# A change to a kernel

A Trainium2 kernel in raw Bass. Each change is traced through the code before it is run; then its result is given, and at the end why.

## The inputs

From the reference program:

~~~python
kernel_name = 'mk_cond_resid_d2_seqx_r4_488e15'
~~~

The reference program's inputs, by name, type and shape:

~~~text
x: float32 [4, 512, 256]
cond_1024: float32 [4, 256]
L0_cond_base_up: float32 [256, 256]
L0_cond_base_down: float32 [256, 256]
L0_cond_ln_gamma: float32 [256]
L0_cond_ln_beta: float32 [256]
L0_cond_W1: float32 [256, 256]
L0_cond_bias1: float32 [256]
L0_cond_W2: float32 [256, 8192]
L0_cond_bias2: float32 [8192]
L1_cond_Wx: float32 [256, 256]
L1_cond_Wh: float32 [256, 256]
L1_cond_b: float32 [256]
~~~

## The kernel

This version passes the check below. Parts that the changes do not touch are left out, as marked.

~~~python
from contextlib import ExitStack
import concourse.bass as bass
from concourse import mybir
F32 = mybir.dt.float32
BF16 = mybir.dt.bfloat16
ALU = mybir.AluOpType
ACT = mybir.ActivationFunctionType
AX = mybir.AxisListType
P = 128
RANK = 8
LN_EPS = 1e-5
TS = 16
PAIR = 2 * TS
NPART = 3
def adaptive_lowrank_then_recurrence(nc, x, cond, base_up, base_down, ln_gamma, ln_beta, W1, bias1, W2,
                                     bias2, Wx, Wh, b_rnn, out):
    B, T, D = x.shape
    K2 = D // P
    NTYPE = 4
    A1, B1, A2, B2 = range(NTYPE)
    Q = B * RANK
    WCOL = D * RANK
    CH = 512
    NCH = WCOL // CH
    HC = CH // 2
    NTT = T // P
    NTILE = T // TS
# ... lines 28 to 34 stand in the diff
    T1 = P - T0
    WARM = 16
    assert B * PAIR == P
    assert Q == 32 and K2 == 2 and D == 256 and T == 512 and NCH == 4
    with ExitStack() as ctx:
        def sb(name, shape, dt=F32):
            return ctx.enter_context(nc.sbuf_tensor(name, shape, dt))
        def sem(name):
            return ctx.enter_context(nc.semaphore(name))
        bank = [ctx.enter_context(nc.psum_tensor(f"bank{i}", [P, 512], F32)) for i in range(8)]
        cond_sb = sb("cond_sb", [B, D])
# ... lines 46 to 53 stand in the diff
        down_sb = sb("down_sb", [P, K2, D])
        wx_sb = sb("wx_sb", [P, K2, D])
        wh_sb = sb("wh_sb", [P, K2, D])
        b_rows = sb("b_rows", [NPART, D])
        zeros = sb("zeros", [P, P])
        ident = sb("ident", [P, P])
        sel3 = sb("sel3", [P, P // RANK, RANK])
        rmask = sb("rmask", [P, RANK])
        bmask = sb("bmask", [P, B])
        qmask = sb("qmask", [P, NCH])
        quadrant = sb("quadrant", [NCH, NCH, Q])
        ones = sb("ones", [P, TC // 2], BF16)
        stats = sb("stats", [B, 6])
        mv = sb("mv", [B, 2])
        std = sb("std", [B, 1])
        rstd = sb("rstd", [B, 1])
        cn = sb("cn", [B, D])
        eps_sb = sb("eps_sb", [B, 1])
        cT = sb("cT", [P, K2, B])
# ... lines 73 to 79 stand in the diff
        a1d = sb("a1d", [P, D])
        a2m = sb("a2m", [P, B, D])
        b1m = sb("b1m", [P, B, D])
        upT = sb("upT", [P, K2, D])
        wd = sb("wd", [P, B, K2, D])
        wu = sb("wu", [P, B, K2, D])
        xT = sb("xT", [P, K2, B, T])
# ... lines 87 to 91 left out
        x2T = sb("x2T", [P, K2, T * B])
        whp = [sb(f"whp{i}", [P, K2, D], BF16) for i in range(NPART)]
        wxp = [sb(f"wxp{i}", [P, K2, D], BF16) for i in range(NPART)]
        wres = sb("wres", [P, 2, K2, D])
        b_part = sb("b_part", [NPART, 2, D], BF16)
        b_res = sb("b_res", [NPART, 2, D])
        b3 = sb("b3", [NPART, NPART, D])
        b3h = sb("b3h", [P, D], BF16)
        xp = [sb(f"xp{i}", [P, K2, TC], BF16) for i in range(NPART)]
        x_res = sb("x_res", [P, K2, TC])
        h_ring = w2_sb[:, :, A2:].rearrange("p k j n -> p k (j n)")[:, :, 0:RING * W].rearrange(
# ... lines 103 to 105 left out
        l_ring = sb("l_ring", [P, K2, 2, W], BF16)
        y_sb = sb("y_sb", [P, K2, B, PAIR])
        o_sb = sb("o_sb", [P, D])
        h_hi = h_ring.bitcast(BF16).rearrange("p k s (b w) -> p k s b w", w=2)[:, :, :, :, 1]
        h_start_hi = h_start[:].bitcast(BF16).rearrange("p k (b w) -> p k b w", w=2)[:, :, :, 1]
        r_hi = r_ring[:].bitcast(BF16).rearrange("p k s (b w) -> p k s b w", w=2)[:, :, :, :, 1]
# ... lines 112 to 117 stand in the diff
        ld_up = sem("ld_up")
        ld_w2 = [[[sem(f"ld_w2_{j}_{c}_{k}") for k in range(K2)] for c in range(2)] for j in range(NTYPE)]
        ld_b = sem("ld_b")
        ld_wx = sem("ld_wx")
        ld_wh = sem("ld_wh")
        const_ready = sem("const_ready")
# ... lines 124 to 128 left out
        cn_ready = sem("cn_ready")
        condT_ready = sem("condT_ready")
        cT_psum = sem("cT_psum")
        cT_ready = sem("cT_ready")
        hpre_ready = sem("hpre_ready")
        g_ready = sem("g_ready")
        grep_ready = sem("grep_ready")
        tr_ready = sem("tr_ready")
        tr_moved = sem("tr_moved")
        upT_psum = sem("upT_psum")
        upT_ready = sem("upT_ready")
        w_ready = [sem(f"w_ready{j}") for j in range(NTYPE)]
        fac_ready = [sem(f"fac_ready{j}") for j in range(NTYPE)]
        b2d_ready = sem("b2d_ready")
        a1d_ready = sem("a1d_ready")
        a2_rows = sem("a2_rows")
        b1_rows = sem("b1_rows")
        a2T_psum = sem("a2T_psum")
        a2T_ready = sem("a2T_ready")
        b1T_psum = sem("b1T_psum")
        b1T_ready = sem("b1T_ready")
# ... lines 150 to 152 left out
        v0_ready = sem("v0_ready")
# ... lines 154 to 159 left out
        x2_first = sem("x2_first")
        x2_next = sem("x2_next")
        x2_rest = sem("x2_rest")
        a2m_ready = sem("a2m_ready")
        b1m_ready = sem("b1m_ready")
# ... lines 165 to 180 left out
        h_ready = sem("h_ready")
        r_ready = sem("r_ready")
        l_ready = sem("l_ready")
        z_ready = sem("z_ready")
        y_ready = sem("y_ready")
        yT_ready = sem("yT_ready")
# ... lines 187 to 197 stand in the diff
            return h_start[:, k] if pair == 0 and s == 0 else h_ring[:, k, slot(pair, s - 1)]
        def state_hi_before(pair, s, k):
# ... lines 200 to 206 stand in the diff
        MOVE = (4, 5, 8, 9, 10)
        INPUTS = (11, 11, 0, 11, 10, 9)
        LOW_DOWN, LOW_UP, MID, UP = range(4)
        def job(tile, j):
            n = NJ * tile + j - FIRST_J
            if not 0 <= n < NFILL:
# ... lines 213 to 221 left out
        def zbank(p, q, m):
            return bank[4 * p + 2 * q + m]
        def job_out(tile, j):
            return bank[4 * (1 - tile % 2) + 1 + j % 3][:, P:P + D]
        def rows_out(tile):
            return bank[4 * (1 - tile % 2) + 3][:, 2 * P:4 * P]
        def over_pairs(body):
            for pair in range(NPAIR):
                body(pair, pair == 0, pair == NPAIR - 1)
        @block.sync
        def _(sp):
            w2v = W2.rearrange("(k p) (j n) -> k p j n", p=P, j=NTYPE)
            def load_x(n):
                sp.dma_start(x_sb[:, :, n], x[:, P * n:P * (n + 1)].rearrange("b p d -> p b d")).then_inc(ld_x[n], 16)
# ... lines 236 to 244 stand in the diff
            load_w2(A2)
# ... lines 246 to 268 stand in the diff
            nc.gpsimd.memset(ones[:], 1.0).then_inc(const_ready, 1)
            nc.gpsimd.memset(b3h[:], 0.0).then_inc(pool_step, 1)
            nc.gpsimd.memset(eps_sb[:], LN_EPS).then_inc(const_ready, 1)
            pool.wait_ge(pool_step, 2)
            nc.gpsimd.affine_select(out=ident[:], in_=zeros[:], compare_op=ALU.not_equal, fill=1.0, base=0,
                                    pattern=[[-1, P]], channel_multiplier=1).then_inc(const_ready, 1)
            nc.gpsimd.affine_select(out=sel3[:].rearrange("p q r -> p (q r)"), in_=zeros[:],
                                    compare_op=ALU.not_equal, fill=1.0, base=0,
                                    pattern=[[-RANK, P // RANK], [-1, RANK]],
                                    channel_multiplier=1).then_inc(const_ready, 1)
            pool.wait_ge(const_ready, 4)
            nc.gpsimd.tensor_copy(quadrant[:], ident[0:NCH, 0:NCH].unsqueeze(2).broadcast_to(
                [NCH, NCH, Q])).then_inc(quadrant_ready, 1)
            count = [2]
            def then_wait(ins):
                count[0] += 1
                ins.then_inc(pool_step, 1)
                pool.wait_ge(pool_step, count[0])
            def parts(src, dst):
                then_wait(nc.gpsimd.tensor_copy(dst[0][:], src[:]))
                then_wait(nc.gpsimd.tensor_tensor(wres[:, 0], src[:], dst[0][:], ALU.subtract))
                then_wait(nc.gpsimd.tensor_copy(dst[1][:], wres[:, 0]))
                then_wait(nc.gpsimd.tensor_tensor(wres[:, 1], wres[:, 0], dst[1][:], ALU.subtract))
                return nc.gpsimd.tensor_copy(dst[2][:], wres[:, 1])
# ... lines 293 to 300 left out
            row = ident[0:NPART, 0:NPART]
            then_wait(nc.gpsimd.tensor_scalar(b3[:, 0], b_part[:, 0], row[:, 0:1], None, ALU.mult))
            then_wait(nc.gpsimd.tensor_scalar(b3[:, 1], b_part[:, 1], row[:, 1:2], None, ALU.mult))
            then_wait(nc.gpsimd.tensor_scalar(b3[:, 2], b_res[:, 1], row[:, 2:3], None, ALU.mult))
            then_wait(nc.gpsimd.tensor_tensor(b3[:, 0], b3[:, 0], b3[:, 1], ALU.add))
            nc.gpsimd.tensor_tensor(b3h[0:NPART], b3[:, 0], b3[:, 2], ALU.add).then_inc(bp_ready, 1)
            pool.wait_ge(ld_wh, 16)
            parts(wh_sb, whp).then_inc(whp_ready, 1)
            pool.wait_ge(w_ready[B2], 2)
            nc.gpsimd.memset(h_ring[:, :, :, B:W], 0.0).then_inc(pad_ready, 1)
            pool.wait_ge(whp_ready, 1)
            pool.wait_ge(ld_wx, 16)
            parts(wx_sb, wxp).then_inc(wxp_ready, 1)
        @block.scalar
        def _(act):
# ... lines 316 to 325 stand in the diff
            nc.scalar.preload_act_table(ACT.Gelu)
            act.wait_ge(condT_ready, 1)
            for m in range(K2):
                nc.scalar.copy(h_start[:, m, 0:B], bank[7][:, B * m:B * (m + 1)]).then_inc(h_ready, 1)
            for k in range(K2):
# ... lines 331 to 344 stand in the diff
                act.wait_ge(mid_psum, m + 1)
                nc.scalar.activation(mid0[:, m].rearrange("p b t -> p (b t)"), bank[4 + m][:], ACT.Gelu).then_inc(
                    mid_ready, 1)
            act.wait_ge(a2_rows, 1)
# ... lines 349 to 356 stand in the diff
            def x_part1(col0):
                nc.scalar.copy(xp[0][:], x2T[:, :, bass.ds(col0, TC)]).then_inc(xp1_ready, 1)
            def x_part2(tile_no):
                act.wait_ge(xr_ready, tile_no)
                nc.scalar.copy(xp[1][:], x_res[:]).then_inc(xp2_ready, 1)
# ... lines 362 to 372 stand in the diff
            def fill_rows(tile):
                n, b = unit_of(tile)
                act.wait_ge(rows_psum, tile + 1)
                nc.scalar.copy(xT[:, :, b, P * n:P * (n + 1)],
                               rows_out(tile).rearrange("p (k t) -> p k t", k=K2)).then_inc(rows_moved, 1)
            def states(pair, first, last):
                for s in range(PAIR):
                    tile, i = 2 * pair + s // TS, s % TS
                    for m in range(K2):
                        act.wait_ge(z_ready, 2 * PAIR * pair + 2 * s + m + 1)
                        zt = zbank(s // TS, s % 2, m)[:, B * (s % TS // 2):B * (s % TS // 2 + 1)]
                        nc.scalar.activation(h_ring[:, m, slot(pair, s), 0:B], zt, ACT.Tanh).then_inc(h_ready, 1)
                    if not (last and s >= TS):
                        if i == 0:
# ... lines 387 to 390 left out
                            if (tile + 1) % (P // TS) == 0:
                                act.wait_ge(x2_fill, B * K2 * ((tile + 1) // (P // TS)))
                            if tile > 2:
                                act.wait_ge(y_ready, tile - 2)
                            x_part1((PAIR * pair + TS * (s // TS + 1)) * B)
                        if i == 1:
# ... lines 397 to 404 stand in the diff
                        fill_rows(tile)
                if last:
                    move_rows(pair)
            over_pairs(states)
        @block.vector
        def _(dve):
            steps = [0]
            def then_wait(ins):
                steps[0] += 1
                ins.then_inc(dve_step, 1)
# ... lines 415 to 420 left out
            then_wait(nc.vector.tensor_scalar(cn[:], cond_sb[:], mv[:, 0:1], rstd[:], ALU.subtract, ALU.mult))
            dve.wait_ge(ld_gb, 32)
            then_wait(nc.vector.tensor_tensor(cn[:], cn[:], gamma_sb[:], ALU.mult))
            nc.vector.tensor_tensor(cn[:], cn[:], beta_sb[:], ALU.add).then_inc(cn_ready, 1)
            dve.wait_ge(const_ready, 4)
            nc.vector.tensor_reduce(rmask[:], sel3[:].rearrange("p q r -> p r q"), AX.X, ALU.add)
            nc.vector.tensor_reduce(qmask[:], ident[:].rearrange("p (e q) -> p e q", q=Q), AX.X, ALU.add)
            then_wait(nc.vector.tensor_reduce(bmask[:], sel3[:].rearrange("p (j b) r -> p b j r", b=B), AX.XY,
# ... lines 429 to 435 stand in the diff
                dve.wait_ge(w_ready[j], c + 1)
                tmp = wmul[:, c].rearrange("p (d r) -> p d r", r=RANK)
# ... lines 438 to 452 stand in the diff
                    dve.wait_ge(h_ready, 2 * PAIR * pair + 2 * s + k + 1)
                    nc.vector.tensor_tensor(r_ring[:, k, q, 0:B], state_before(pair, s, k)[:, 0:B],
                                            state_hi_before(pair, s, k)[:, 0:B], ALU.subtract).then_inc(r_ready, 1)
                for k in range(K2):
                    dve.wait_ge(r_ready, 2 * PAIR * pair + 2 * s + k + 1)
                    nc.vector.tensor_tensor(l_ring[:, k, q, 0:B], r_ring[:, k, q, 0:B], r_hi[:, k, q, 0:B],
                                            ALU.subtract).then_inc(l_ready, 1)
# ... lines 460 to 488 stand in the diff
                make_x2(n, TS, T0).then_inc(x2_next, 1)
            def x_res1(tile_no, col0):
                dve.wait_ge(xp1_ready, tile_no)
                nc.vector.tensor_tensor(x_res[:], x2T[:, :, bass.ds(col0, TC)], xp[0][:],
                                        ALU.subtract).then_inc(xr_ready, 1)
            def x_part3(tile_no):
                dve.wait_ge(xp2_ready, tile_no)
                nc.vector.tensor_tensor(xp[2][:], x_res[:], xp[1][:], ALU.subtract).then_inc(xp3_ready, 1)
            def output_sum(p, col0, in_pair):
                if p == 0 and not (isinstance(in_pair, int) and in_pair == 0):
                    dve.wait_ge(yT_ready, K2 * in_pair)
                for k in range(K2):
                    last = nc.vector.tensor_tensor(
                        y_sb[:, k, :, TS * p:TS * (p + 1)],
                        x2T[:, k, bass.ds(col0, TC)].rearrange("p (t b) -> p b t", b=B),
                        h_ring[:, k, slot(in_pair, TS * p):slot(in_pair, TS * p) + TS, 0:B].rearrange("p t b -> p b t"), ALU.add)
                last.then_inc(y_ready, 1)
            def rest_of_first_quarter(i):
                if i in (3, 5):
                    n = {3: 1, 5: 0}[i]
                    dve.wait_ge(up_rest, 2 - n)
                    make_x2(n, T0, P).then_inc(x2_rest, 1)
            def move_low(tile, j, which, b, k):
                dve.wait_ge(low_psum, 4 * b + 2 * (which - LOW_DOWN) + k + 1)
                dst, base = (wd, down_sb) if which == LOW_DOWN else (wu, upT)
                nc.vector.tensor_tensor(dst[:, b, k], job_out(tile, j), base[:, k], ALU.add).then_inc(low_moved, 1)
            def fill_x2(tile, j, u, n):
                t, b = unit_of(u)
                dve.wait_ge(fup_psum, K2 * u + n + 1)
                nc.vector.scalar_tensor_tensor(
                    out=x2T[:, n].rearrange("p (t b) -> p b t", b=B)[:, b, P * t:P * (t + 1)],
                    in0=xT[:, n, b, P * t:P * (t + 1)], scalar=2.0, in1=job_out(tile, j)[:, 0:P], op0=ALU.mult,
                    op1=ALU.add).then_inc(x2_fill, 1)
            def residues(pair, first, last):
                for s in range(PAIR):
# ... lines 524 to 526 left out
                    if not (last and s >= TS):
                        if i == 1:
                            x_res1(tile + 1, (PAIR * pair + TS * (s // TS + 1)) * B)
                        if i == 2:
                            x_part3(tile + 1)
                    if s == SUMS and not first:
                        output_sum(1, (PAIR * pair - TS) * B, pair - 1)
                    if s == TS + SUMS:
                        output_sum(0, PAIR * pair * B, pair)
# ... lines 536 to 542 left out
                if last:
                    dve.wait_ge(h_ready, 2 * PAIR * (pair + 1) + 2)
                    output_sum(1, (PAIR * pair + TS) * B, pair)
            over_pairs(residues)
        @block.tensor
        def _(pe):
            zeros_h = zeros[:].bitcast(BF16)
            pe.wait_ge(pool_step, 1)
            def keep_busy(n):
                for _ in range(n):
                    nc.tensor.matmul(bank[0][:, 0:D], zeros_h[:, 0:P], zeros_h[:, 0:D], start=True, stop=True)
            keep_busy(WARM)
            pe.wait_ge(const_ready, 4)
            pe.wait_ge(ld_cond, 16)
            for k in range(K2):
                last = nc.tensor.transpose(bank[7][:, B * k:B * (k + 1)], cond_sb[:, P * k:P * (k + 1)],
                                           ident[0:B, 0:B])
            last.then_inc(condT_ready, 1)
# ... lines 561 to 567 stand in the diff
                for b in range(B):
                    last = nc.tensor.transpose(bank[6 - k][:, P * b:P * (b + 1)], x_sb[:, b, 0, P * k:P * (k + 1)],
                                               ident[:])
                last.then_inc(tr_ready, 1)
            def base_down_product(m, k):
                pe.wait_ge(tr_moved, k + 1)
                nc.tensor.matmul(columns(bank[4 + m][:]), down_sb[:, k, P * m:P * (m + 1)], xT[:, k, :, 0:P],
                                 start=(k == 0), stop=False, skip_group_check=True)
            def w_products(j, c):
                for k in range(K2):
                    pe.wait_ge(ld_w2[j][c][k], 16)
# ... lines 579 to 590 stand in the diff
                                               ident[:])
                last.then_inc(done, 1)
            def base_up_product(n, k):
                nc.tensor.matmul(bank[4 + n][:], upT[:, k, P * n:P * (n + 1)],
                                 mid0[:, k].rearrange("p b t -> p (b t)"), start=(k == 0), stop=False,
                                 skip_group_check=True)
            def v0_product(k):
                ins = nc.tensor.matmul(columns(bank[6][:, 0:B * T0]), b1T[:, k].rearrange("p e q -> p (e q)"),
                                       mid0[:, k, :, 0:T0], start=(k == 0), stop=(k == K2 - 1))
                if k == K2 - 1:
                    ins.then_inc(v0_psum, 1)
            def v1_product(h, k):
                ins = nc.tensor.matmul(bank[7][:, 2 * T1 * h:2 * T1 * (h + 1)].rearrange("p (b t) -> p b t", b=2),
                                       b1T[:, k].rearrange("p e q -> p (e q)"), mid0[:, k, 2 * h:2 * h + 2, T0:P],
                                       start=(k == 0), stop=(k == K2 - 1))
                if h == 1 and k == K2 - 1:
                    ins.then_inc(v1_psum, 1)
            def a1_first_product(n):
                nc.tensor.matmul(columns(bank[4 + n][:])[:, :, 0:T0], a1d[:, P * n:P * (n + 1)], v0_sb[:], start=False,
                                 stop=True, skip_group_check=True).then_inc(up_psum, 1)
            def a1_rest_product(n, h):
                if h == 0:
                    pe.wait_ge(x2_next, 2 - n)
                pe.wait_ge(v1_ready, 2 * h + 2)
                ins = nc.tensor.matmul(columns(bank[4 + n][:])[:, 2 * h:2 * h + 2, T0:P], a1d[:, P * n:P * (n + 1)],
                                       v1_sb[:, 2 * h:2 * h + 2], start=False, stop=True, skip_group_check=True)
                if h == 1:
                    ins.then_inc(up_rest, 1)
# ... lines 619 to 654 stand in the diff
                                        start=(k == 0), stop=(k == K2 - 1))
            last.then_inc(u_psum, 1)
            w_products(B2, 1)
            pe.wait_ge(ld_up, 16)
            for i in range(K2 * K2):
# ... lines 660 to 681 stand in the diff
                                 skip_group_check=True)
            def first_input_product(q, m, k):
                rhs = x2T[:, k, 0:TC].rearrange("p (t q b) -> p t q b", q=2, b=B)[:, :, q, :]
                return nc.tensor.matmul(zbank(0, q, m)[:, 0:TC // 2], wx_sb[:, k, P * m:P * (m + 1)], rhs, start=False,
                                        stop=False, skip_group_check=True)
            def input_product(p, n):
                q, m, i = n // 26, n // 13 % K2, n % 13
                zb = zbank(p, q, m)[:, 0:TC // 2]
                if i == 0:
                    bias_start(p, q, m)
                else:
                    k, (w, v) = (i - 1) // 6, PAIRS6[(i - 1) % 6]
                    rhs = xp[v][:, k].rearrange("p (t q b) -> p t q b", q=2, b=B)[:, :, q, :]
                    nc.tensor.matmul(zb, wxp[w][:, k, P * m:P * (m + 1)], rhs, start=False, stop=False,
                                     skip_group_check=True)
            def output_transpose(done_pair, n):
                if n == 0:
                    pe.wait_ge(y_ready, 2 * done_pair + 2)
                    if not (isinstance(done_pair, int) and done_pair == 0):
                        pe.wait_ge(o_ready, done_pair)
                nc.tensor.transpose(zbank(1, 0, 0)[:, D + P * n:D + P * (n + 1)],
                                    y_sb[:, n].rearrange("p b t -> p (b t)"), ident[:]).then_inc(yT_ready, 1)
            def low_product(tile, j, e, which, b, k):
                if which == LOW_DOWN:
# ... lines 706 to 712 stand in the diff
                if e == 1:
                    ins.then_inc(low_psum, 1)
            def mid_product(tile, j, k, u, m):
                t, b = unit_of(u)
                if k == 0 and m == 0:
                    pe.wait_ge(rows_moved, u + 1)
# ... lines 719 to 722 left out
                ins = nc.tensor.matmul(job_out(tile, j)[:, 0:P], wd[:, b, k, P * m:P * (m + 1)],
                                       xT[:, k, b, P * t:P * (t + 1)], start=(k == 0), stop=(k == K2 - 1))
                if k == K2 - 1:
                    ins.then_inc(fmid_psum, 1)
            def up_product(tile, j, k, u, n):
# ... lines 728 to 732 left out
                ins = nc.tensor.matmul(job_out(tile, j)[:, 0:P], wu[:, b, k, P * n:P * (n + 1)], mid_fill[:, k],
                                       start=(k == 0), stop=(k == K2 - 1))
                if k == K2 - 1:
                    ins.then_inc(fup_psum, 1)
            def turn_rows(tile):
# ... lines 738 to 740 left out
                for k in range(K2):
                    last = nc.tensor.transpose(rows_out(tile)[:, P * k:P * (k + 1)], x_sb[:, b, n, P * k:P * (k + 1)],
                                               ident[:])
                last.then_inc(rows_psum, 1)
            def state_products(pair, s):
                p, q = s // TS, s % 2
                col0 = B * (s % TS // 2)
                done = 2 * PAIR * pair + 2 * s
                closes = not (pair == 0 and s == 0)
                def product(part, k, m, rhs, stop=False):
                    n = B if stop else W
                    return nc.tensor.matmul(zbank(p, q, m)[:, col0:col0 + n], whp[part][:, k, P * m:P * (m + 1)],
                                            rhs[:, 0:n], start=False, stop=stop, skip_group_check=True)
                for k in range(K2):
                    pe.wait_ge(h_ready, done + k + 1)
# ... lines 756 to 758 left out
                pe.wait_ge(r_ready, done + 1)
# ... lines 760 to 762 left out
                pe.wait_ge(r_ready, done + 2)
                for part in range(2):
                    product(part, 1, 0, r_hi[:, 1, q, :])
                pe.wait_ge(l_ready, done + 1)
                product(0, 0, 0, l_ring[:, 0, q, :])
                pe.wait_ge(l_ready, done + 2)
                ins = product(0, 1, 0, l_ring[:, 1, q, :], stop=closes)
                if closes:
                    ins.then_inc(z_ready, 1)
# ... lines 772 to 774 left out
                ins = product(0, 1, 1, l_ring[:, 1, q, :], stop=closes)
                if closes:
                    ins.then_inc(z_ready, 1)
            def recurrence(pair, first, last):
                for s in range(PAIR):
                    p = s // TS
                    tile, i = 2 * pair + p, s % TS
# ... lines 782 to 800 stand in the diff
                        if made[0] == MID:
                            mid_product(tile, i // 2, i % 2, made[1], made[2])
                        if made[0] == UP:
                            up_product(tile, i // 2, i % 2, made[1], made[2])
                    if tile < NUNIT and i == TURN_ROWS:
                        turn_rows(tile)
                    if i >= FILL and not (last and p == 1):
# ... lines 808 to 811 left out
                            if tile == 0:
                                pe.wait_ge(x2_rest, K2)
                                pe.wait_ge(wxp_ready, 1)
                        e = i - FILL
                        for n in range(sum(INPUTS[:e]), sum(INPUTS[:e + 1])):
                            input_product(1 - p, n)
# ... lines 818 to 850 stand in the diff
def kernel(**inputs):
    import numpy as _np
    import concourse.bacc as _bacc
    from concourse import mybir as _mybir
    from concourse.bass_utils import run_bass_kernel_spmd as _run
    nc = _bacc.Bacc("TRN2", target_bir_lowering=False, num_devices=1)
# ... lines 857 to 866 left out
~~~

## The check

Each version is built for the chip and then run in the instruction-level simulator with its race detector on. The run must end, and the outputs must be finite and agree with the reference within bounds. A version can fail by a data race, a semaphore race, a deadlock, NaN or inf, wrong values, a read of memory that it has not written, or a refusal by the build. The simulator fills memory that was never written with NaN and refuses most reads of bytes that still belong to an earlier tile. The race detector takes semaphore waits and drains, with what follows from them, as order. Queue order serves between TensorE's matmuls and transposes, except in the row-tile case below; on another engine it does not order a compute instruction's write after an earlier compute instruction's read, whatever the distance. It also counts as data races, when nothing orders them, two engines on one PSUM bank and 32-partition quadrant, reads included; two matmuls from different row tiles of one tiling mode into one bank and quadrant; and two Pool instructions in which different Q7 cores both read or both write the same 16 partitions, the cores being counted from each operand's start partition. A wait on an engine's compute instruction covers its earlier compute instructions. Most reads of SBUF or PSUM bytes last written under another tensor's name are refused, padding included.

## Change 1, to the kernel above

~~~diff
--- before.py
+++ after.py
@@ -28,7 +28,6 @@
     NPAIR = NTILE // 2
     RING = 2 * PAIR
     TC = TS * B
-    DC = CH // RANK
     DH = HC // RANK
     W = 52
     T0 = PAIR
@@ -46,8 +45,8 @@
         gamma_sb = sb("gamma_sb", [B, D])
         beta_sb = sb("beta_sb", [B, D])
         w1_sb = sb("w1_sb", [P, K2, D])
-        bias1_sb = sb("bias1_sb", [P, K2])
-        bias2_sb = sb("bias2_sb", [NCH, NTYPE, CH])
+        bias1_sb = sb("bias1_sb", [1, D])
+        bias2_sb = sb("bias2_sb", [NCH, NTYPE, 2, HC])
         w2_sb = sb("w2_sb", [P, K2, NTYPE, WCOL])
         x_sb = sb("x_sb", [P, B, NTT, D])
         up_sb = sb("up_sb", [P, K2, D])
@@ -73,7 +72,7 @@
         gT = sb("gT", [P, K2, B])
         gRep = sb("gRep", [P, K2, B, RANK])
         wmul = sb("wmul", [P, 2, HC])
-        fac = [sb(f"fac{j}", [P, DC]) for j in range(NTYPE)]
+        fac = [sb(f"fac{j}", [P, 2, DH]) for j in range(NTYPE)]
         a2T = sb("a2T", [P, K2, NCH, Q])
         b1T = sb("b1T", [P, K2, NCH, Q])
         b2d = sb("b2d", [P, D])
@@ -112,6 +111,7 @@
         ld_cond = sem("ld_cond")
         ld_gb = sem("ld_gb")
         ld_w1 = sem("ld_w1")
+        ld_bias1 = sem("ld_bias1")
         ld_bias2 = sem("ld_bias2")
         ld_x = [sem(f"ld_x{n}") for n in range(NTT)]
         ld_down = sem("ld_down")
@@ -187,11 +187,13 @@
         o_ready = sem("o_ready")
         out_done = sem("out_done")
         block = ctx.enter_context(nc.Block())
-        ORDER = (A2, B2, A1, B1)
+        PLACE = {A2: 0, B2: 2, B1: 0, A1: 2}
         def wbank(j, c):
-            return bank[2 * (j % 2) + c][:, 0:HC]
-        def turned(e):
-            return bank[7 - e][0:2 * Q, P:2 * P].rearrange("p (k e q) -> p k e q", k=K2, q=Q)[:, :, e]
+            return bank[PLACE[j] + c][:, 0:HC]
+        def turned(c):
+            return bank[7 - c][:, P:2 * P].rearrange("p (e q) -> p e q", q=Q)
+        def hpre(m):
+            return (bank[7], bank[3])[m][:, D + B * m:D + B * (m + 1)]
         def slot(pair, s):
             return (PAIR * pair + s) % RING
         def state_before(pair, s, k):
@@ -200,7 +202,7 @@
             return h_start_hi[:, k] if pair == 0 and s == 0 else h_hi[:, k, slot(pair, s - 1)]
         SUMS, TURN, ROWS = 3, 4, 5
         FILL, NJ, TURN_ROWS = 10, 5, 12
-        FIRST_J = 2
+        FIRST_J = 3
         NUNIT = B * (NTT - 1)
         NMAKE = B * 8
         NFILL = NMAKE + 4 * (NUNIT - B)
@@ -236,9 +238,8 @@
             def load_w2(j):
                 for c in range(2):
                     for k in range(K2):
-                        sp.dma_start(w2_sb[:, k, j].rearrange("p (e n) -> p e n", n=CH)[:, :, HC * c:HC * (c + 1)],
-                                     w2v[k, :, j].rearrange("p (e n) -> p e n", n=CH)[:, :, HC * c:HC * (c + 1)]
-                                     ).then_inc(ld_w2[j][c][k], 16)
+                        sp.dma_start(w2_sb[:, k, j, 2 * CH * c:2 * CH * (c + 1)],
+                                     w2v[k, :, j, 2 * CH * c:2 * CH * (c + 1)]).then_inc(ld_w2[j][c][k], 16)
             sp.dma_start(w1_sb[:], W1.rearrange("(k p) n -> p k n", p=P)).then_inc(ld_w1, 16)
             load_x(0)
             sp.dma_start(down_sb[:], base_down.rearrange("(k p) n -> p k n", p=P)).then_inc(ld_down, 16)
@@ -246,23 +247,21 @@
             load_w2(B2)
             sp.dma_start(up_sb[:], base_up.rearrange("(k p) n -> p k n", p=P)).then_inc(ld_up, 16)
             sp.dma_start(wh_sb[:], Wh.rearrange("(k p) n -> p k n", p=P)).then_inc(ld_wh, 16)
+            load_w2(B1)
             load_w2(A1)
-            load_w2(B1)
             sp.dma_start(wx_sb[:], Wx.rearrange("(k p) n -> p k n", p=P)).then_inc(ld_wx, 16)
             for n in range(1, NTT):
                 load_x(n)
             def write_pair(done_pair):
                 sp.wait_ge(o_ready, done_pair + 1)
-                for b in range(B):
-                    sp.dma_start(out[b, bass.ds(done_pair * PAIR, PAIR), :],
-                                 o_sb[PAIR * b:PAIR * (b + 1), :]).then_inc(out_done, 16)
+                sp.dma_start(out[:, PAIR * done_pair:PAIR * (done_pair + 1), :], o_sb[:]).then_inc(out_done, 16)
             def output(pair, first, last):
                 if not first:
                     write_pair(pair - 1)
                 if last:
                     write_pair(pair)
             over_pairs(output)
-            sp.wait_ge(out_done, 16 * B * NPAIR)
+            sp.wait_ge(out_done, 16 * NPAIR)
         @block.gpsimd
         def _(pool):
             nc.gpsimd.memset(zeros[:], 0.0).then_inc(pool_step, 1)
@@ -316,10 +315,9 @@
             act.dma_start(cond_sb[:], cond).then_inc(ld_cond, 16)
             act.dma_start(gamma_sb[:], ln_gamma.partition_broadcast(B)).then_inc(ld_gb, 16)
             act.dma_start(beta_sb[:], ln_beta.partition_broadcast(B)).then_inc(ld_gb, 16)
-            act.dma_start(bias1_sb[:], bias1.rearrange("(k p) -> p k", p=P),
-                          allow_slow_non_contiguous=True).then_inc(ld_w1, 16)
+            act.dma_start(bias1_sb[:], bias1.rearrange("(o n) -> o n", o=1)).then_inc(ld_bias1, 16)
             act.dma_start(b_rows[:], b_rnn.partition_broadcast(NPART)).then_inc(ld_b, 16)
-            act.dma_start(bias2_sb[:], bias2.rearrange("(j e n) -> e j n", j=NTYPE, n=CH)).then_inc(ld_bias2, 16)
+            act.dma_start(bias2_sb[:], bias2.rearrange("(j c e n) -> e j c n", j=NTYPE, c=2, n=HC)).then_inc(ld_bias2, 16)
             act.wait_ge(const_ready, 4)
             act.wait_ge(var_ready, 1)
             nc.scalar.activation(std[:], mv[:, 1:2], ACT.Sqrt, bias=eps_sb[:]).then_inc(std_ready, 1)
@@ -331,14 +329,11 @@
                 act.wait_ge(tr_ready, k + 1)
                 nc.scalar.copy(xT[:, k, :, 0:P], bank[6 - k][:].rearrange("p (b t) -> p b t", b=B)).then_inc(
                     tr_moved, 1)
-            act.wait_ge(hpre_ready, 1)
-            act.wait_ge(ld_w1, 32)
             for m in range(K2):
-                nc.scalar.activation(gT[:, m, :], bank[7][:, 32 + B * m:32 + B * (m + 1)], ACT.Gelu,
-                                     bias=bias1_sb[:, m:m + 1]).then_inc(g_ready, 1)
+                act.wait_ge(hpre_ready, m + 1)
+                nc.scalar.activation(gT[:, m, :], hpre(m), ACT.Gelu).then_inc(g_ready, 1)
             act.wait_ge(a2T_psum, 1)
-            nc.scalar.copy(a2T[0:2 * Q], turned(0).unsqueeze(2).broadcast_to([2 * Q, K2, NCH, Q])).then_inc(
-                a2T_ready, 1)
+            nc.scalar.copy(a2T[:, 0], turned(0)).then_inc(a2T_ready, 1)
             act.wait_ge(upT_psum, 1)
             nc.scalar.copy(upT[:].rearrange("p k n -> p (k n)"), bank[7][:]).then_inc(upT_ready, 1)
             for m in range(K2):
@@ -349,8 +344,7 @@
             for b in range(B):
                 nc.scalar.mul(a2m[:, b], bank[6][:, 0:D], bmask[:, b:b + 1]).then_inc(a2m_ready, 1)
             act.wait_ge(b1T_psum, 1)
-            nc.scalar.copy(b1T[0:2 * Q], turned(0).unsqueeze(2).broadcast_to([2 * Q, K2, NCH, Q])).then_inc(
-                b1T_ready, 1)
+            nc.scalar.copy(b1T[:, 0], turned(0)).then_inc(b1T_ready, 1)
             act.wait_ge(v1_psum, 1)
             for b in range(B):
                 nc.scalar.mul(v1_sb[:, b], bank[7][:, T1 * b:T1 * (b + 1)], bmask[:, b:b + 1]).then_inc(v1_ready, 1)
@@ -362,11 +356,11 @@
             def move_rows(done_pair):
                 act.wait_ge(yT_ready, K2 * (done_pair + 1))
                 if not (isinstance(done_pair, int) and done_pair == 0):
-                    act.wait_ge(out_done, 16 * B * done_pair)
+                    act.wait_ge(out_done, 16 * done_pair)
                 nc.scalar.copy(o_sb[:], zbank(1, 0, 0)[:, D:2 * D]).then_inc(o_ready, 1)
             def mask_b1(b):
                 act.wait_ge(b1_rows, 1)
-                nc.scalar.mul(b1m[:, b], bank[6][:, D:2 * D], bmask[:, b:b + 1]).then_inc(b1m_ready, 1)
+                nc.scalar.mul(b1m[:, b], bank[7][:, 0:D], bmask[:, b:b + 1]).then_inc(b1m_ready, 1)
             def fill_mid(tile, j, u, m):
                 act.wait_ge(fmid_psum, K2 * u + m + 1)
                 nc.scalar.activation(mid_fill[:, m], job_out(tile, j)[:, 0:P], ACT.Gelu).then_inc(fmid_ready, 1)
@@ -397,8 +391,8 @@
                             x_part2(tile + 1)
                     if s == ROWS and not first:
                         move_rows(pair - 1)
-                    if tile == 0 and 2 <= i < 2 + B:
-                        mask_b1(i - 2)
+                    if tile == 0 and 5 <= i < 5 + B:
+                        mask_b1(i - 5)
                     if i < FILL and i % 2 == 1 and (made := job(tile, i // 2)) and made[0] == MID:
                         fill_mid(tile, i // 2, made[1], made[2])
                     if tile < NUNIT and i == TURN_ROWS:
@@ -429,7 +423,7 @@
                                               ALU.add))
             dve.wait_ge(cT_psum, 1)
             nc.vector.tensor_copy(cT[:].rearrange("p k b -> p (k b)"),
-                                  bank[7][:, 16:16 + K2 * B]).then_inc(cT_ready, 1)
+                                  bank[6][:, 0:K2 * B]).then_inc(cT_ready, 1)
             dve.wait_ge(g_ready, 2)
             nc.vector.tensor_copy(gRep[:], gT[:].unsqueeze(3).broadcast_to([P, K2, B, RANK])).then_inc(grep_ready, 1)
             def keep_rank(j, c):
@@ -438,15 +432,16 @@
                 then_wait(nc.vector.tensor_tensor(
                     tmp, wbank(j, c).rearrange("p (d r) -> p d r", r=RANK),
                     rmask[:].unsqueeze(1).broadcast_to([P, DH, RANK]), ALU.mult))
-                nc.vector.tensor_reduce(fac[j][:, DH * c:DH * (c + 1)], tmp, AX.X, ALU.add).then_inc(fac_ready[j], 1)
+                nc.vector.tensor_reduce(fac[j][:, c], tmp, AX.X, ALU.add).then_inc(fac_ready[j], 1)
                 dve.wait_ge(fac_ready[j], c + 1)
-            def spread_chunks(dst, j):
-                return nc.vector.tensor_tensor(dst[:].rearrange("p (e n) -> p e n", e=NCH),
-                                               fac[j][:].unsqueeze(1).broadcast_to([P, NCH, DC]),
-                                               qmask[:].unsqueeze(2).broadcast_to([P, NCH, DC]), ALU.mult)
-            def copy_turned(dst):
-                return nc.vector.tensor_copy(dst[2 * Q:4 * Q],
-                                             turned(1).unsqueeze(2).broadcast_to([2 * Q, K2, NCH, Q]))
+            def spread(dst, j, c):
+                return nc.vector.tensor_tensor(dst[:, P * c:P * (c + 1)].rearrange("p (e n) -> p e n", e=NCH),
+                                               fac[j][:, c].unsqueeze(1).broadcast_to([P, NCH, DH]),
+                                               qmask[:].unsqueeze(2).broadcast_to([P, NCH, DH]), ALU.mult)
+            def make_x2(n, t0, t1):
+                return nc.vector.scalar_tensor_tensor(
+                    out=x2T[:, n].rearrange("p (t b) -> p b t", b=B)[:, :, t0:t1], in0=xT[:, n, :, t0:t1], scalar=2.0,
+                    in1=bank[4 + n][:].rearrange("p (b t) -> p b t", b=B)[:, :, t0:t1], op0=ALU.mult, op1=ALU.add)
             def residue(pair, s):
                 q = s % 2
                 for k in range(K2):
@@ -460,29 +455,25 @@
             keep_rank(A2, 0)
             keep_rank(A2, 1)
             dve.wait_ge(a2T_psum, 2)
-            copy_turned(a2T).then_inc(a2T_ready, 1)
+            nc.vector.tensor_copy(a2T[:, 1], turned(1)).then_inc(a2T_ready, 1)
             keep_rank(B2, 0)
+            spread(b2d, B2, 0).then_inc(b2d_ready, 1)
             dve.wait_ge(u_psum, 1)
             nc.vector.tensor_tensor(u_sb[:], bank[6][:].rearrange("p (b t) -> p b t", b=B),
                                     bmask[:].unsqueeze(2).broadcast_to([P, B, P]), ALU.mult).then_inc(u_ready, 1)
             keep_rank(B2, 1)
-            spread_chunks(b2d, B2).then_inc(b2d_ready, 1)
+            spread(b2d, B2, 1).then_inc(b2d_ready, 1)
             residue(0, 0)
-            keep_rank(A1, 0)
-            keep_rank(A1, 1)
-            spread_chunks(a1d, A1).then_inc(a1d_ready, 1)
             keep_rank(B1, 0)
             keep_rank(B1, 1)
             dve.wait_ge(b1T_psum, 2)
-            copy_turned(b1T).then_inc(b1T_ready, 1)
+            nc.vector.tensor_copy(b1T[:, 1], turned(1)).then_inc(b1T_ready, 1)
             dve.wait_ge(v0_psum, 1)
             nc.vector.tensor_tensor(v0_sb[:], bank[6][:, 0:B * T0].rearrange("p (b t) -> p b t", b=B),
                                     bmask[:].unsqueeze(2).broadcast_to([P, B, T0]), ALU.mult).then_inc(v0_ready, 1)
-            def make_x2(n, t0, t1):
-                return nc.vector.scalar_tensor_tensor(
-                    out=x2T[:, n].rearrange("p (t b) -> p b t", b=B)[:, :, t0:t1], in0=xT[:, n, :, t0:t1], scalar=2.0,
-                    in1=bank[4 + n][:].rearrange("p (b t) -> p b t", b=B)[:, :, t0:t1], op0=ALU.mult, op1=ALU.add)
             for n in range(K2):
+                keep_rank(A1, n)
+                spread(a1d, A1, n).then_inc(a1d_ready, 1)
                 dve.wait_ge(up_psum, n + 1)
                 make_x2(n, 0, TS).then_inc(x2_first, 1)
             for n in (1, 0):
@@ -561,7 +552,7 @@
             keep_busy(6)
             def bias_product(j, c):
                 nc.tensor.matmul(wbank(j, c), quadrant[:].rearrange("e i q -> e (i q)"),
-                                 bias2_sb[:, j, HC * c:HC * (c + 1)], start=True, stop=False, skip_group_check=True)
+                                 bias2_sb[:, j, c], start=True, stop=False, skip_group_check=True)
             def columns(ps, b=B):
                 return ps.rearrange("p (b t) -> p b t", b=b)
             def first_transposes(k):
@@ -579,12 +570,17 @@
                     for e in range(NCH):
                         last = nc.tensor.matmul(wbank(j, c)[Q * e:Q * (e + 1), :],
                                                 gRep[:, k].rearrange("p b r -> p (b r)"),
-                                                w2_sb[:, k, j, CH * e + HC * c:CH * e + HC * (c + 1)], start=False,
+                                                w2_sb[:, k, j, HC * (NCH * c + e):HC * (NCH * c + e + 1)], start=False,
                                                 stop=(k == K2 - 1), skip_group_check=True)
                 last.then_inc(w_ready[j], 1)
-            def factor_transpose(j, done):
-                for e in range(2):
-                    nc.tensor.transpose(bank[7 - e][0:2 * Q, P:2 * P], fac[j][:], ident[:]).then_inc(done, 1)
+            def turn_factor(j, done):
+                for c in range(2):
+                    for e in range(NCH):
+                        last = nc.tensor.matmul(bank[7 - c][Q * e:Q * (e + 1), P:2 * P].rearrange("p (e q) -> p e q", q=Q),
+                                                fac[j][:, c],
+                                                ident[:, Q * e:Q * (e + 1)].unsqueeze(1).broadcast_to([P, NCH, Q]),
+                                                start=True, stop=True)
+                    last.then_inc(done, 1)
             def rows_again(src, out, done):
                 for k in range(K2):
                     last = nc.tensor.transpose(out[:, P * k:P * (k + 1)], src[:, k].rearrange("p e q -> p (e q)"),
@@ -619,36 +615,42 @@
             pe.wait_ge(ld_x[0], 16)
             first_transposes(0)
             first_transposes(1)
+            pe.wait_ge(ld_bias1, 16)
+            pe.wait_ge(h_ready, 2)
+            for m in range(K2):
+                nc.tensor.matmul(hpre(m), bias1_sb[:, P * m:P * (m + 1)], ident[0:1, 0:1].broadcast_to([1, B]),
+                                 start=True, stop=False, skip_group_check=True)
             pe.wait_ge(cn_ready, 1)
-            pe.wait_ge(h_ready, 2)
             for k in range(K2):
-                last = nc.tensor.transpose(bank[7][:, 16 + B * k:16 + B * (k + 1)], cn[:, P * k:P * (k + 1)],
+                last = nc.tensor.transpose(bank[6][:, B * k:B * (k + 1)], cn[:, P * k:P * (k + 1)],
                                            ident[0:B, 0:B])
             last.then_inc(cT_psum, 1)
-            pe.wait_ge(ld_w1, 32)
+            pe.wait_ge(ld_down, 16)
+            base_down_product(0, 0)
+            pe.wait_ge(ld_w1, 16)
             pe.wait_ge(cT_ready, 1)
             for m in range(K2):
                 for k in range(K2):
-                    last = nc.tensor.matmul(bank[7][:, 32 + B * m:32 + B * (m + 1)], w1_sb[:, k, P * m:P * (m + 1)],
-                                            cT[:, k, :], start=(k == 0), stop=(k == K2 - 1))
-            last.then_inc(hpre_ready, 1)
-            pe.wait_ge(ld_down, 16)
-            for m in range(K2):
-                for k in range(K2):
-                    base_down_product(m, k)
+                    last = nc.tensor.matmul(hpre(m), w1_sb[:, k, P * m:P * (m + 1)], cT[:, k, :], start=False,
+                                            stop=(k == K2 - 1), skip_group_check=True)
+                last.then_inc(hpre_ready, 1)
+            base_down_product(0, 1)
+            for k in range(K2):
+                base_down_product(1, k)
             pe.wait_ge(ld_bias2, 16)
             pe.wait_ge(quadrant_ready, 1)
-            for j in (A2, B2):
-                for c in range(2):
-                    bias_product(j, c)
+            for c in range(2):
+                bias_product(A2, c)
             pe.wait_ge(grep_ready, 1)
             w_products(A2, 0)
             w_products(A2, 1)
+            for c in range(2):
+                bias_product(B2, c)
             w_products(B2, 0)
             pe.wait_ge(fac_ready[A2], 2)
-            factor_transpose(A2, a2T_psum)
+            turn_factor(A2, a2T_psum)
             for c in range(2):
-                bias_product(A1, c)
+                bias_product(B1, c)
             pe.wait_ge(a2T_ready, 2)
             for k in range(K2):
                 last = nc.tensor.matmul(columns(bank[6][:]), a2T[:, k].rearrange("p e q -> p (e q)"), xT[:, k, :, 0:P],
@@ -660,22 +662,21 @@
                 last = nc.tensor.transpose(bank[7][:, P * i:P * (i + 1)],
                                            up_sb[:, i % K2, P * (i // K2):P * (i // K2 + 1)], ident[:])
             last.then_inc(upT_psum, 1)
+            w_products(B1, 0)
             pe.wait_ge(u_ready, 1)
-            pe.wait_ge(b2d_ready, 1)
             for m in range(K2):
+                pe.wait_ge(b2d_ready, m + 1)
                 nc.tensor.matmul(columns(bank[4 + m][:]), b2d[:, P * m:P * (m + 1)], u_sb[:], start=False, stop=True,
                                  skip_group_check=True).then_inc(mid_psum, 1)
             rows_again(a2T, bank[6][:, 0:D], a2_rows)
             for c in range(2):
-                bias_product(B1, c)
+                bias_product(A1, c)
+            w_products(B1, 1)
             pe.wait_ge(upT_ready, 1)
             for n in range(K2):
                 for k in range(K2):
                     pe.wait_ge(mid_ready, max(n, k) + 1)
                     base_up_product(n, k)
-            w_products(A1, 0)
-            w_products(A1, 1)
-            w_products(B1, 0)
             PAIRS6 = [(0, 0), (1, 0), (2, 0), (0, 1), (1, 1), (0, 2)]
             def bias_start(p, q, m):
                 nc.tensor.matmul(zbank(p, q, m)[:, 0:TC // 2], b3h[:, P * m:P * (m + 1)], ones[:], start=True, stop=False,
@@ -706,7 +707,7 @@
                     pe.wait_ge(a2m_ready, b + 1)
                     left, right = a2m, b2d
                 else:
-                    pe.wait_ge(b1m_ready, B if tile == 0 else b + 1)
+                    pe.wait_ge(b1m_ready, b + 1)
                     left, right = b1m, a1d
                 ins = nc.tensor.matmul(job_out(tile, j)[:, P * e:P * (e + 1)], left[:, b, P * k:P * (k + 1)],
                                        right[:, P * e:P * (e + 1)], start=True, stop=True)
@@ -782,19 +783,18 @@
                     if not (first and s == 0):
                         state_products(pair, s)
                     else:
+                        for m in range(K2):
+                            first_input_product(0, m, 1).then_inc(z_ready, 1)
+                        first_input_product(1, 0, 1)
+                        bias_start(0, 1, 1)
                         for k in range(K2):
-                            pe.wait_ge(x2_first, k + 1)
-                            for m in range(K2):
-                                ins = first_input_product(0, m, k)
-                                if k == K2 - 1:
-                                    ins.then_inc(z_ready, 1)
-                        for k in range(K2):
-                            for m in range(K2):
-                                first_input_product(1, m, k)
+                            first_input_product(1, 1, k)
                     if TURN <= s < TURN + K2 and not first:
                         output_transpose(pair - 1, s - TURN)
                     if tile == 0 and i < 2 * K2:
                         a1_rest_product(1 - i // 2, i % 2)
+                    if tile == 0 and i == 2 * K2:
+                        rows_again(b1T, bank[7][:, 0:D], b1_rows)
                     if i < FILL and (made := job(tile, i // 2)):
                         if made[0] in (LOW_DOWN, LOW_UP):
                             low_product(tile, i // 2, i % 2, *made)
@@ -818,33 +818,37 @@
                 if last:
                     for n in range(K2):
                         output_transpose(pair, n)
-            pe.wait_ge(fac_ready[A1], 2)
+            pe.wait_ge(fac_ready[B1], 2)
+            pe.wait_ge(a2m_ready, B)
+            turn_factor(B1, b1T_psum)
+            w_products(A1, 0)
+            pe.wait_ge(b1T_ready, 2)
+            for k in range(K2):
+                v0_product(k)
             pe.wait_ge(bp_ready, 1)
             for m in range(K2):
                 bias_start(0, 0, m)
             pe.wait_ge(whp_ready, 1)
             pe.wait_ge(pad_ready, 3)
             state_products(0, 0)
-            w_products(B1, 1)
-            pe.wait_ge(fac_ready[B1], 2)
-            pe.wait_ge(a2m_ready, B)
-            factor_transpose(B1, b1T_psum)
-            for m in range(K2):
-                bias_start(0, 1, m)
-            pe.wait_ge(b1T_ready, 2)
-            for k in range(K2):
-                v0_product(k)
+            pe.wait_ge(v0_ready, 1)
+            pe.wait_ge(a1d_ready, 1)
+            a1_first_product(0)
+            w_products(A1, 1)
             for k in range(K2):
                 v1_product(0, k)
-            pe.wait_ge(a1d_ready, 1)
-            pe.wait_ge(v0_ready, 1)
-            for n in range(K2):
-                a1_first_product(n)
-            rows_again(b1T, bank[6][:, D:2 * D], b1_rows)
+            pe.wait_ge(ld_wx, 16)
+            pe.wait_ge(x2_first, 1)
+            for m in range(K2):
+                first_input_product(0, m, 0)
+            bias_start(0, 1, 0)
+            first_input_product(1, 0, 0)
+            pe.wait_ge(a1d_ready, 2)
+            a1_first_product(1)
             for k in range(K2):
                 v1_product(1, k)
-            pe.wait_ge(ld_wx, 16)
             pe.wait_ge(pad_ready, 4)
+            pe.wait_ge(x2_first, K2)
             over_pairs(recurrence)
 _INS = ["x", "cond_1024", "L0_cond_base_up", "L0_cond_base_down", "L0_cond_ln_gamma", "L0_cond_ln_beta",
         "L0_cond_W1", "L0_cond_bias1", "L0_cond_W2", "L0_cond_bias2", "L1_cond_Wx", "L1_cond_Wh", "L1_cond_b"]
~~~

### Trace

1. Hunks in order.
 - DC removed.
 - bias1_sb becomes [1, D]; bias2_sb becomes [NCH, NTYPE, 2, HC]; fac becomes [P, 2, DH].
 - ld_bias1 added.
 - PLACE puts A2 and B1 in banks 0,1 and B2 and A1 in banks 2,3. turned(c) is bank 7-c, columns 128:256. hpre(0) is bank 7, columns 256:260; hpre(1) is bank 3, columns 260:264.
 - FIRST_J 2 to 3. W2 loads are contiguous halves, B1 before A1.
 - Output is one DMA per pair; out_done counts 16 per pair.
 - ACT: bias loads; Gelu reads hpre(m) with no bias; the turned copies are full width; mask_b1 reads bank 7 at i = 5..8.
 - DVE: cT is copied from bank 6, columns 0:8; spread per half; B1 comes before A1.
 - PE: bias1 product, cn transposes into bank 6, turn_factor, reordered products and start sequence, rows_again of b1T at i = 4.

2. Layout of W2. Half c now covers columns 1024c..1024c+1023, and product e uses `HC * (NCH * c + e)`. For c = 1, e = 2 that is 1536..1791, inside the half waited on through ld_w2[j][1][k]. With RANK 8 these are d = 192..223. spread writes `dst[:, P * c:...]` at 128 + 32*2 = 192. The two agree. bias2 is rearranged "(j c e n)", in the same order.

3. turn_factor. The stationary operand is fac[j][:, c], [128, 32]; the moving one is the identity slice [128, 4, 32]; the output is 32 partitions from 32e by 128 columns. The result at row 32e+d is fac[32e+q, c, d], repeated over four blocks, which is what a2T[:, c] wants. Each start=True clears one quadrant only, and none of these results accumulates. Legal and right.

4. Does the bias1 product survive? `ident[0:1, 0:1].broadcast_to([1, B])` is 1.0, so the product puts bias1 into all four columns. The later W1 products use start=False. Between them bank 7 and bank 3 get no other start: the cn transposes go to bank 6 and base_down_product(0, 0) to bank 4. The bits hold.

5. Bank 7 before hpre(0): ACT reads bank 7 for h_start, then `pe.wait_ge(h_ready, 2)` stands before the write. Closed by that line. Bank 3, which holds hpre(1), is next written by bias_product(B2, 1), in other columns, which follows grep_ready; that follows g_ready 2.

6. Bank 6 before the cn transposes. `first_transposes(0)` writes `bank[6 - k]` with k = 0, so all 512 columns of bank 6, and increments tr_ready. ACT then runs `act.wait_ge(tr_ready, k + 1)` and `nc.scalar.copy(xT[:, k, :, 0:P], bank[6 - k][:]...)`, incrementing tr_moved to 1 when the read is done. PE next does these waits: ld_bias1 16, h_ready 2, cn_ready 1; then `nc.tensor.transpose(bank[6][:, B * k:B * (k + 1)], cn...)`. Does one of them cover ACT's read?
 - h_ready 2 comes from the two h_start copies, which ACT issues before the bank 6 copy. It covers only what precedes it.
 - ld_bias1 is a DMA issued at the start of ACT's program.
 - cn_ready comes from DVE. The visible cn chain uses mv, rstd, gamma and beta. Its ACT input is std_ready, from the Sqrt, which is also ahead of the bank 6 copy. Six DVE lines before the first cn operation are left out; none of the visible statistics needs xT.
 - The wait on tr_moved sits in base_down_product, and its first call, `base_down_product(0, 0)`, comes after the cn transposes.
 So nothing printed orders ACT's read of bank 6 before PE's write of columns 0:8.

7. Is the overlap harmless? Columns 0:8 hold x for batch 0, times 0..7, which xT still needs. Even disjoint columns would not help: the Trainium skill's PSUM page says that TensorE writing and ScalarE reading one bank and quadrant at once is a collision and gives wrong read data. Before the change this transpose went to bank 7, columns 16:24, behind h_ready 2. The move to bank 6 brought no tr_moved wait with it.

8. The DVE read of bank 6 for cT: PE waits cT_ready before the W1 products, and the next bank 6 writer is turn_factor(A2, ...) c = 1, later still. Ordered.

9. Banks 0..3 afterwards. bias_product(B1) follows fac_ready[A2] 2. bias_product(A1) follows b2d_ready 2, which comes after both B2 reads. bias_start(0, 0, m) follows fac_ready[B1] 2. bias_start(0, 1, 0) on bank 2 follows a1d_ready 1, after keep_rank(A1, 0). bias_start(0, 1, 1) on bank 3 follows a1d_ready 2. All are covered.

10. Deadlock check at the start. PE turn_factor(B1) needs a2m_ready 4, which ACT gives after a2_rows; PE has already issued that. keep_rank(A1, 0) needs w_ready[A1] 1, issued before v0. DVE then waits up_psum 1, which a1_first_product(0) gives after a1d_ready 1. keep_rank(A1, 1) needs w_products(A1, 1), issued right after that. x2_first 1 and 2 follow. No cycle.

11. Bank 7 late. rows_again at i = 4 comes after a1_rest_product has waited v1_ready 4, so ACT's v1 reads are done. mask_b1 waits b1_rows and reads at i = 5..8; turn_rows at i = 12 comes behind later h_ready waits. First jobs at j = 3 use bank 5, after make_x2(1) at i = 3. Ordered.

12. Output DMA: [4, 32, 256] against [128, 256], equal in elements and in order, b outermost. Whether the builder accepts the differing shapes is not settled by any printed line. out_done thresholds of 16 per pair match one DMA each.

13. Weighing. The one followed fault is step 6: ACT's copy out of bank 6 against PE's cn transposes into it. It needs no unlucky schedule for a detector that goes by waits. The other moves are covered; the output DMA's shape is a small risk of a refusal. Expected: a data race on PSUM bank 6.

Verdict before the run: it fails with a data race (chance of passing: 7 in 100).

### Result

The version failed with a data race.

~~~text
PsumBankConflict: PSUM bank conflict (core 0): PE WRITE(bank6) and the earlier Activation READ(bank6) both use PSUM bank 6, partitions 0-31, and nothing orders them: the earlier instruction is Activation instruction #10 and engine PE is only synchronized with Activation instructions through #9.
Prior Instruction I-185 : ACT TensorCopy wait:S[tr_ready]>=1 out=[dt.float32@xT_set:[[4096, 128], [512, 4], [1, 128]]] in=[dt.float32@bank6_set:[[512, 128], [1, 512]]]  update:S[tr_moved]++1
Current Instruction I-7022 :  PE Matmult wait:S[cn_ready]>=1 out=[dt.float32@bank6_set:[[512, 128], [1, 4]]] in=[dt.float32@ident_set:[[128, 4], [1, 4]], dt.float32@cn_set:[[256, 4], [1, 128]]] start_tensor_calc=True stop_tensor_calc=True is_transpose=True tile_size=(32, 128) tile_position=(0, 0) 
~~~

## Trying a fix

Step 6 found this fault. The message's Activation instruction #10, I-185, is the copy out of bank 6 that raises tr_moved; I-7022 is the cn transpose, ordered through #9 only. The patch supplies a wait on tr_moved before that write.

~~~diff
--- before.py
+++ after.py
@@ -622,4 +622,5 @@
                                  start=True, stop=False, skip_group_check=True)
             pe.wait_ge(cn_ready, 1)
+            pe.wait_ge(tr_moved, 1)
             for k in range(K2):
                 last = nc.tensor.transpose(bank[6][:, B * k:B * (k + 1)], cn[:, P * k:P * (k + 1)],
~~~

Count 1 of tr_moved comes from the copy at k = 0, which reads bank 6, so its read now ends before the cn transposes. That copy needs only tr_ready 1, already issued by PE, and no cn result, so no cycle arises. Bank 5 stays guarded by the count of 2 in base_down_product(0, 1). The remaining risk is a later fault hidden by this early stop, among the many moved products and left-out lines. Chance of passing: 84 in 100.

The patched version passed the check.

The run confirms that one wait cures the race and that no later fault was hidden; the patched version was not run on a chip. It gives up overlap of the `cn` transposes with ACT's bank 6 copy. Issuing `base_down_product(0, 0)`, with its `ld_down` wait, before them would put its own `tr_moved` wait there too; that was not run. The forecast's "needs only tr_ready 1" is false: ACT's copy also stands behind `act.wait_ge(const_ready, 4)`, `var_ready` and `condT_ready`.

## Why change 1 failed

The rule is the checker's wait-based order: a wait on an ACT compute instruction covers the instruction it counts and ACT's earlier compute instructions, not a later read. Before the change the transposes went to `bank[7]`, columns 16:24, whose ACT readers `h_ready` 2 covered. The Trainium skill's PSUM page calls a TensorE write beside a ScalarE read of one bank and quadrant `PSUM_COLLISION`, which spoils the read. A chip is exposed whenever the two overlap. It is also exposed when the transposes land in columns 0:8 before ACT has read them, since `xT` then takes `cn` values. Neither was run on a chip.

The trace in hindsight. The trace's forecast of a data race was right, by the right cause. Steps 6 and 7 decided it: the first lists what each wait before the transposes covers, the second gives the former bank. The left-out DVE lines that step 6 mentions are settled by the message. Step 11's "Ordered" for bank 5 rests partly on left-out lines placing `rest_of_first_quarter`. The patched version settles step 12's doubt about the output DMA's shapes and supports steps 9 to 11 in the simulator only.

To carry over. When a PSUM scratch result moves to another bank, find the last access, read or write, that each other engine makes to that bank and quadrant. Check that the waits before the new write, with what follows from them, cover that very access, not merely an earlier instruction of the same engine.
